# A change to a kernel

A Trainium2 kernel in Tile for eight cores. Each change is traced through the code before it is run; then its result is given, and at the end why.

## The inputs

From the reference program:

~~~python
kernel_name = 'mk_metaformer_d1_conv_nchw256_r4_0c400a'
_drawn_inputs = setup_float32
def setup_float32(seed: int=0):
    np.random.seed(seed)
    _w = jnp.asarray
    def _rec_inputs():
        import jax
        import jax.numpy as jnp
        _gk = jax.random.key(0)
        x = -0.0003957 + 1 * jax.random.normal(jax.random.fold_in(_gk, 1), (16, 64, 56, 56), jnp.float32)
        return x
    x = _rec_inputs()
    def _L0_conv_setup():
        import jax, jax.numpy as jnp
        import numpy as np
        B, C, H, W = (16, 64, 56, 56)
        K = 7
        G = 16
        RR = 4
        CR = C // RR
        EPS = 1e-05
        key = jax.random.key(0)
        ks = jax.random.split(key, 7)
        s1 = 1.0 / np.sqrt(C)
        s2 = 1.0 / np.sqrt(CR)
        return {'x': jax.random.normal(ks[0], (B, C, H, W), jnp.float32), 'w1': jax.random.uniform(ks[1], (CR, C), jnp.float32, -s1, s1), 'b1': jax.random.uniform(ks[2], (CR,), jnp.float32, -s1, s1), 'gamma': jnp.ones((CR,), jnp.float32), 'beta': jnp.zeros((CR,), jnp.float32), 'w2': jax.random.uniform(ks[3], (K * K * G, CR), jnp.float32, -s2, s2), 'b2': jax.random.uniform(ks[4], (K * K * G,), jnp.float32, -s2, s2)}
    _L0_conv_all = _L0_conv_setup()
    _L0_conv_in = {k: v for k, v in _L0_conv_all.items() if k in ('w1', 'b1', 'gamma', 'beta', 'w2', 'b2')}
    del _L0_conv_all
    def _L0_ffn_setup():
        import jax, jax.numpy as jnp
        import numpy as np
        TOP_K = 2
        key = jax.random.key(0)
        ks = jax.random.split(key, 4)
        B, L, D, H, E = (8, 1024, 64, 256, 8)
        s = 0.02
        return {'x': jax.random.normal(ks[0], (B, L, D), jnp.float32), 'Wg': jax.random.normal(ks[1], (D, E), jnp.float32) * s, 'bg': jnp.zeros((E,), jnp.float32), 'W1': jax.random.normal(ks[2], (E, D, H), jnp.float32) * s, 'b1': jnp.zeros((E, H), jnp.float32), 'W2': jax.random.normal(ks[3], (E, H, D), jnp.float32) * s, 'b2': jnp.zeros((E, D), jnp.float32)}
    _L0_ffn_all = _L0_ffn_setup()
    _L0_ffn_in = {k: v for k, v in _L0_ffn_all.items() if k in ('Wg', 'bg', 'W1', 'b1', 'W2', 'b2')}
    del _L0_ffn_all
    return {'x': x, 'L0_conv_w1': _L0_conv_in['w1'], 'L0_conv_b1': _L0_conv_in['b1'], 'L0_conv_gamma': _L0_conv_in['gamma'], 'L0_conv_beta': _L0_conv_in['beta'], 'L0_conv_w2': _L0_conv_in['w2'], 'L0_conv_b2': _L0_conv_in['b2'], 'L0_ffn_Wg': _L0_ffn_in['Wg'], 'L0_ffn_bg': _L0_ffn_in['bg'], 'L0_ffn_W1': _L0_ffn_in['W1'], 'L0_ffn_b1': _L0_ffn_in['b1'], 'L0_ffn_W2': _L0_ffn_in['W2'], 'L0_ffn_b2': _L0_ffn_in['b2']}
def setup_float32(seed=0):
    import zlib
    import numpy as np
    out = dict(_drawn_inputs(seed))
    spreads = {'L0_conv_gamma': (1.0, 0.2),
     'L0_conv_beta': (0.0, 0.1),
     'L0_ffn_bg': (0.0, 0.496),
     'L0_ffn_b1': (0.0, 0.8),
     'L0_ffn_b2': (0.0, 0.368)}
    factors = {'L0_conv_b1': 8.0, 'L0_ffn_Wg': 2.804, 'L0_ffn_W1': 8.0, 'L0_ffn_W2': 7.475}
    for name, (base, spread) in spreads.items():
        noise = np.random.default_rng([zlib.crc32(name.encode()), seed]).standard_normal(out[name].shape)
        drawn = base * np.exp(spread * noise) if base else spread * noise
        out[name] = jnp.asarray(drawn.astype(out[name].dtype))
    for name, factor in factors.items():
        out[name] = (out[name] * factor).astype(out[name].dtype)
    return out
def setup_inputs():
    return {k: jnp.asarray(v).astype(jnp.bfloat16) for k, v in setup_float32(0).items()}
~~~

## The kernel

This version passes the check below.

~~~python
import numpy as np
import concourse.bass as bass
import concourse.tile as tile
from concourse import mybir
BF = mybir.dt.bfloat16
F32 = mybir.dt.float32
HF = mybir.dt.float16
ACT = mybir.ActivationFunctionType
ALU = mybir.AluOpType
AX = mybir.AxisListType
H = W = 56
PX = H * W
NB = 7
TS = 448
STEPS = (4, 8, 8, 8, 8, 8, 8, 4)
NS = len(STEPS)
H0 = [sum(STEPS[:s]) for s in range(NS)]
KK = 17
M7 = 7 * KK
WP = 62
ROW = WP * 128
def input_shard_spec():
    return {"x": (("core_a", "core_b", "hbm"), None, None, None)}
def _consts():
    c = np.zeros((128, 128 + 128 + 64 + 7 + 7 * 91 + 2 * M7 + 16), np.float32)
    o = 0
    blk = np.eye(64) - 1.0 / 64
    c[0:64, 0:64] = blk
    c[64:128, 64:128] = blk
    o = 128
    c[:, o : o + 128] = np.eye(128)
    o = 256
    c[0:64, o : o + 64] = np.eye(64)
    c[64:128, o : o + 64] = np.eye(64)
    o = 320
    for w in range(7):
        c[w * KK : (w + 1) * KK, o + w] = 1.0
    o = 327
    for w in range(7):
        for i in range(7):
            for j in range(7):
                c[i * 7 + j, o + w * 91 + i * 13 + w + j] = 1.0
    o = 327 + 637
    for w in range(7):
        for k in range(KK):
            c[k, o + w * KK + k] = 1.0
    o = 327 + 637 + M7
    for p in range(112):
        h2, wc = divmod(p, 56)
        c[p, o + wc % 7 * KK : o + wc % 7 * KK + KK] = 1.0
        c[p, o + M7 + h2 * 8 + wc // 7] = 1.0
    sel = np.zeros((128, M7), np.float32)
    for w in range(7):
        for v in range(7):
            for k in range(KK):
                sel[w * KK + k, v * KK + k] = 1.0 / 56.0
    return c.astype(np.float16), sel
def kernel(tc: tile.TileContext, ins: dict, outs: list) -> None:
    nc = tc.nc
    x = ins["x"]
    out = outs[0]
    groups = [list(range(8))]
    cnp, selnp = _consts()
    cdram = nc.inline_tensor(cnp, name="k_consts")
    sdram = nc.inline_tensor(selnp, name="k_sel")
    zdram = nc.inline_tensor(np.zeros(8192, np.float16), name="k_zero")
    with (
        tc.tile_pool(name="const", bufs=1) as cp,
        tc.tile_pool(name="big", bufs=1) as bp,
        tc.tile_pool(name="work", bufs=2) as wp,
        tc.tile_pool(name="psum", bufs=1, space=bass.MemoryType.PSUM) as pp,
        tc.tile_pool(name="dram", bufs=1, space=bass.MemoryType.DRAM) as dp,
    ):
        with tc.manual_schedule(engines={mybir.EngineType.PE, mybir.EngineType.Activation, mybir.EngineType.DVE, mybir.EngineType.Pool, mybir.EngineType.SP}):
            V, S, G, P = nc.vector, nc.scalar, nc.gpsimd, nc.tensor
            x_sb = bp.tile([128, PX], BF, name="x_sb")
            xf = x[:, :, :, :].rearrange("i c h w -> (i c) (h w)")
            cst = cp.tile([128, cnp.shape[1]], HF, name="cst")
            S.dma_start(out=cst[:, 0:256], in_=cdram[:, 0:256])
            n = PX // 4
            for q in range(4):
                nc.sync.dma_start(out=x_sb[:, q * n : (q + 1) * n], in_=xf[:, q * n : (q + 1) * n])
            w1t = cp.tile([16, 64], BF, name="w1t")
            S.dma_start(out=w1t[:], in_=ins["L0_conv_w1"][:, :])
            eps_ln = cp.tile([128, 1], F32, name="eps_ln")
            V.memset(eps_ln[:], 1e-6)
            eps_bn = cp.tile([128, 1], F32, name="eps_bn")
            V.memset(eps_bn[:], 1e-5)
            warm = cp.tile([128, 1], F32, name="warm")
            S.activation(warm[:], eps_bn[:], ACT.Sqrt)
            w1m = cp.tile([16, 1], F32, name="w1m")
            w1c = cp.tile([16, 128], HF, name="w1c")
            zt = cp.tile([128, 384], HF, name="zt")
            V.memset(zt[:], 0.0)
            s_w2 = cp.tile([49, 16, KK], BF, name="s_w2")
            sel_f = cp.tile([128, M7], F32, name="sel_f")
            cen = cst[:, 0:128]
            idn = cst[:, 128:256]
            ii = cst[:, 256:320]
            sel7 = cst[:, 320:327]
            selw = cst[0:112, 327 + 637 + M7 : 327 + 637 + 2 * M7]
            msk16 = cst[0:112, 327 + 637 + 2 * M7 : 327 + 637 + 2 * M7 + 16]
            mhalf = cp.tile([128, 8], F32, name="mhalf")
            G.memset(mhalf[:], -0.5)
            wgh = cp.tile([128, 16], HF, name="wgh")
            wglo = cp.tile([128, 16], HF, name="wglo")
            G.memset(wgh[:], 0.0)
            G.memset(wglo[:], 0.0)
            b2bd = cp.tile([16, 128], BF, name="b2bd")
            G.memset(b2bd[:], 0.0)
            w1s = cp.tile([128, 2048], HF, name="w1s")
            w1p = cp.tile([128, 7 * 136], HF, name="w1p")
            V.memset(w1p[:], 0.0)
            tw = cp.tile([128, 16, 128], HF, name="tw")
            V.memset(tw[:], 0.0)
            gb = cp.tile([KK, 2], BF, name="gb")
            V.memset(gb[:, 0:1], 0.0)
            V.memset(gb[:, 1:2], 1.0)
            st = cp.tile([128, 2], F32, name="st")
            V.memset(st[:], 0.0)
            tnt = [cp.tile([128, 4, 2, 64], HF, name=f"tnt{v}") for v in range(2)]
            for v in range(2):
                V.memset(tnt[v][:, :, :, 63:64], 1.0)
            V.tensor_reduce(out=w1m[:], in_=w1t[:], axis=AX.X, op=ALU.add)
            V.tensor_scalar(out=w1m[:], in0=w1m[:], scalar1=1.0 / 64, scalar2=None, op0=ALU.mult)
            V.tensor_tensor(
                out=w1c[:].rearrange("k (i c) -> k i c", i=2), in0=w1t[:].unsqueeze(1).broadcast_to([16, 2, 64]),
                in1=w1m[:].unsqueeze(2).broadcast_to([16, 2, 64]), op=ALU.subtract,
            )
            imt = [bp.tile([128, 8 * 8 * 128], HF, name=f"im{v}") for v in range(2)]
            G.dma_start(out=s_w2[:, :, 0:16], in_=ins["L0_conv_w2"][:, :].rearrange("(t g) k -> t g k", g=16))
            G.dma_start(out=s_w2[:, :, 16:17], in_=ins["L0_conv_b2"][:].rearrange("(t g k) -> t g k", g=16, k=1))
            G.dma_start(out=cst[:, 256:], in_=cdram[:, 256:])
            w1l = cp.tile([128, 2048], BF, name="w1l")
            w1r = cp.tile([128, 2048], BF, name="w1r")
            fw1 = ins["L0_ffn_W1"]
            for i in range(2):
                G.dma_start(
                    out=w1l[64 * i : 64 * i + 64, :].rearrange("c (e h) -> c e h", e=8),
                    in_=fw1[:, :, :].rearrange("e c h -> c e h"),
                )
            last = fw1[:, 63, :]
            G.dma_start(
                out=w1r[:].rearrange("c (e h) -> c e h", e=8),
                in_=bass.AP(last.tensor, last.offset, [[0, 128], [64 * 256, 8], [1, 256]]),
            )
            img_t = dp.tile([WP, WP, 128], HF, name="img_t")
            for a in (0, 59):
                G.dma_start(
                    out=img_t[a : a + 3, :, :].rearrange("w h c -> (w h c)").rearrange("(p f) -> p f", p=128),
                    in_=zt[:, 0:186],
                )
                G.dma_start(out=img_t[3:59, a : a + 3, :].rearrange("w h c -> w (h c)"), in_=zt[0:56, :])
            G.dma_start(out=gb[0:16, 0:1], in_=ins["L0_conv_gamma"][:].rearrange("(k o) -> k o", o=1))
            G.dma_start(out=gb[0:16, 1:2], in_=ins["L0_conv_beta"][:].rearrange("(k o) -> k o", o=1))
            G.dma_start(out=sel_f[:], in_=sdram[:, :])
            wgl = cp.tile([128, 2, 8], BF, name="wgl")
            wgd = cp.tile([128, 8], F32, name="wgd")
            w2s = cp.tile([128, 16, 64], BF, name="w2s")
            G.tensor_tensor(out=w1s[:], in0=w1l[:], in1=w1r[:], op=ALU.subtract)
            xnt = bp.tile([112, 28, 128], HF, name="xnt")
            ss = wp.tile([112, 56], F32, name="ssx", bufs=1)
            sd = wp.tile([112, 56], F32, name="sdx", bufs=1)
            rs = wp.tile([112, 56], F32, name="rsx", bufs=1)
            def center(b, t):
                for j in range(4):
                    q = 4 * b + j
                    P.matmul(t[:112, j * 128 : (j + 1) * 128], x_sb[:, q * 112 : (q + 1) * 112], cen, start=True, stop=True)
                return t[:112, :]
            def hpair():
                t = pp.tile([128, 2, 512], F32, name="cx", tag="h", bufs=2)
                return [t[:, 0, :], t[:, 1, :]]
            def rstd(f):
                S.activation(sd[:, f], ss[:, f], ACT.Sqrt, bias=eps_ln[:112, :], scale=1.0 / 64)
                V.reciprocal(rs[:, f], sd[:, f])
            def normalize(b, t):
                V.tensor_tensor(
                    out=xnt[:, 4 * b : 4 * b + 4, :].rearrange("p j (i c) -> p (j i) c", i=2),
                    in0=t.rearrange("p (g c) -> p g c", c=64),
                    in1=rs[:, 8 * b : 8 * b + 8].unsqueeze(2).broadcast_to([112, 8, 64]),
                    op=ALU.mult,
                )
            def put_img(b0, b1, eng=nc.sync):
                for h2 in range(2):
                    eng.dma_start(
                        out=img_t[3:59, 3 + 8 * b0 + h2 : 3 + 8 * b1 + h2 - 1 : 2, :],
                        in_=xnt[56 * h2 : 56 * h2 + 56, 4 * b0 : 4 * b1, :],
                    )
            def load_im(s, engines=(nc.sync,)):
                rb, h0 = STEPS[s], H0[s]
                im = imt[s % 2]
                for wb in range(8):
                    src = img_t[7 * wb : 7 * wb + 13, h0 : h0 + rb + 6, :]
                    engines[wb % len(engines)].dma_start(
                        out=im[0:91, wb * rb * 128 : (wb + 1) * rb * 128],
                        in_=bass.AP(src.tensor, src.offset, [[128, 7], [ROW, 13], [1, rb * 128]]),
                    )
            for b0, nb, tag in ((0, 2, "h"), (2, 2, "h"), (4, 1, "y"), (5, 1, "y"), (6, 1, "w")):
                if nb == 2:
                    t = pp.tile([128, 2, 512], F32, name="cx", tag="h", bufs=2)
                else:
                    t = pp.tile([128, 1, 512], F32, name="cx1", tag=tag, bufs=2 if tag == "y" else 1)
                for v in range(nb):
                    center(b0 + v, t[:, v, :])
                sq = wp.tile([112, 2, 512], F32, name="sq", bufs=2)
                S.activation(sq[:, 0:nb, :], t[:112, 0:nb, :], ACT.Square)
                V.tensor_reduce(
                    out=ss[:, 8 * b0 : 8 * (b0 + nb)], in_=sq[:, 0:nb, :].rearrange("p b (g c) -> p (b g) c", c=64),
                    axis=AX.X, op=ALU.add,
                )
                if b0 == 0:
                    psw = pp.tile([128, 512], F32, name="psw", tag="m", bufs=1)
                    P.matmul(psw[:, 0:16], w1c[:], idn[0:16, 0:16], start=True, stop=True)
                    V.tensor_copy(
                        w1p[:].rearrange("p (w f) -> p w f", f=136)[:, :, 0:16],
                        psw[:, 0:16].unsqueeze(1).broadcast_to([128, 7, 16]),
                    )
                if b0 == 2:
                    rstd(slice(0, 16))
                    c2 = hpair()
                    t0 = center(0, c2[0])
                    t1 = center(1, c2[1])
                    normalize(0, t0)
                    put_img(0, 1)
            normalize(1, t1)
            put_img(1, 2)
            rstd(slice(16, 56))
            raw = [pp.tile([128, 512], F32, name=f"raw{i}", tag="y", bufs=2) for i in range(2)]
            for w in range(7):
                for i in range(2):
                    P.matmul(
                        raw[i][:M7, 0:TS], w1p[64 * i : 64 * i + 64, w * M7 : (w + 1) * M7],
                        x_sb[64 * i : 64 * i + 64, w : w + 447 * 7 + 1 : 7], start=w == 0, stop=w == 6,
                    )
            load_im(0)
            rexp, rrep, rr, rawsb = [], [], [], []
            for i in range(2):
                a = wp.tile([112, 28, 16], HF, name="rexp")
                V.tensor_tensor(
                    out=a[:], in0=rs[:, i:56:2].unsqueeze(2).broadcast_to([112, 28, 16]),
                    in1=msk16.unsqueeze(1).broadcast_to([112, 28, 16]), op=ALU.mult,
                )
                rexp.append(a)
            for i in range(2):
                a = cp.tile([128, TS], F32, name=f"rawsb{i}")
                S.copy(a[:M7, :], raw[i][:M7, 0:TS])
                rawsb.append(a)
                t = pp.tile([128, 512], F32, name="rrep", tag=("w", "m")[i], bufs=1)
                P.matmul(t[:M7, 0:TS], selw, rexp[i][:].rearrange("p q f -> p (q f)"), start=True, stop=True)
                rrep.append(t)
            for w in range(7):
                ps = pp.tile([128, 512], F32, name="ps_tw", tag="y", bufs=2)
                P.matmul(
                    ps[:91, 0 : 16 * KK], cst[0:49, 327 + w * 91 : 327 + (w + 1) * 91],
                    s_w2[:].rearrange("t g k -> t (g k)"), start=True, stop=True,
                )
                S.copy(tw[0:91, :, w * KK : (w + 1) * KK], ps[:91, 0 : 16 * KK].rearrange("p (g k) -> p g k", g=16))
            bns = cp.tile([128, 2, 6], F32, name="bns")
            for i in range(2):
                V.tensor_tensor(out=rawsb[i][:M7, :], in0=rawsb[i][:M7, :], in1=rrep[i][:M7, 0:TS], op=ALU.mult)
                V.bn_stats(bns[:M7, i, :], rawsb[i][:M7, :])
            mv = cp.tile([128, 2], F32, name="mv")
            V.bn_aggr(mv[:M7, :], bns[:M7, :, :])
            V.tensor_copy(st[:M7, 0:1], mv[:M7, 0:1])
            V.scalar_tensor_tensor(
                out=st[:M7, 1:2], in0=mv[:M7, 0:1], scalar=mv[:M7, 0:1], in1=mv[:M7, 1:2], op0=ALU.mult, op1=ALU.add
            )
            stall = cp.tile([128, 8, 2], F32, name="stall")
            with tc.collective(replica_groups=groups, shared_outs=[stall[:]], sems=1) as cc:
                (recv,) = cc.sems
                inc = cc.remote_dma_broadcast_einops(stall[:], st[:], remote_sem=recv, repeat="R p f -> S p R f")
                cc.wait_inc(recv, inc, acquire=[stall[:]])
            psg = pp.tile([128, 512], F32, name="ps_gb", tag="y", bufs=2)
            P.matmul(psg[:M7, 0:2], cst[0:KK, 327 + 637 : 327 + 637 + M7], gb[:], start=True, stop=True)
            gbr = cp.tile([128, 2], F32, name="gbr")
            V.tensor_copy(gbr[:M7, :], psg[:M7, 0:2])
            load_im(1, (nc.gpsimd, nc.sync))
            c2 = hpair()
            for b in (2, 3):
                normalize(b, center(b, c2[b % 2]))
            wg = ins["L0_ffn_Wg"]
            for i in range(2):
                G.dma_start(out=wgl[64 * i : 64 * i + 64, 0, :], in_=wg[:, :])
            wgrow = wg[63, :]
            G.dma_start(out=wgl[:, 1, :], in_=bass.AP(wgrow.tensor, wgrow.offset, [[0, 128], [1, 8]]))
            for i in range(2):
                G.dma_start(
                    out=w1s[64 * i + 63 : 64 * i + 64, :],
                    in_=ins["L0_ffn_b1"][:, :].rearrange("(o e) h -> o (e h)", o=1),
                )
            for i in range(2):
                G.dma_start(out=b2bd[8 * i : 8 * i + 8, 64 * i : 64 * i + 64], in_=ins["L0_ffn_b2"][:, :])
            for v in range(2):
                z = zdram[0:1]
                G.dma_start(out=imt[v][91:128, :], in_=bass.AP(z.tensor, z.offset, [[0, 37], [1, 8192]]))
            G.dma_start(out=w2s[:], in_=ins["L0_ffn_W2"][:, :, :].rearrange("e (a p) c -> p (e a) c", a=2))
            G.tensor_tensor(out=wgd[:], in0=wgl[:, 0, :], in1=wgl[:, 1, :], op=ALU.subtract)
            for i in range(2):
                p = slice(64 * i, 64 * i + 64)
                f = slice(8 * i, 8 * i + 8)
                G.tensor_copy(wgh[p, f], wgd[p, :])
                G.tensor_tensor(out=wglo[p, f], in0=wgd[p, :], in1=wgh[p, f], op=ALU.subtract)
            for i in range(2):
                G.dma_start(
                    out=wgh[64 * i + 63 : 64 * i + 64, 8 * i : 8 * i + 8],
                    in_=ins["L0_ffn_bg"][:].rearrange("(o e) -> o e", o=1),
                )
            psn = pp.tile([128, 512], F32, name="ps_st", tag="m", bufs=1)
            P.matmul(psn[:M7, 0:16], sel_f[:M7, :], stall[:M7].rearrange("p r f -> p (r f)"), start=True, stop=True)
            bnp = cp.tile([128, 8], F32, name="bnp")
            nv, sdb, rsd, sca, nms, shf = (bnp[:M7, j : j + 1] for j in range(6))
            tot = bnp[:M7, 6:8]
            V.tensor_reduce(out=tot, in_=psn[:M7, 0:16].rearrange("p (r f) -> p f r", f=2), axis=AX.X, op=ALU.add)
            V.scalar_tensor_tensor(out=nv, in0=tot[:, 0:1], scalar=tot[:, 0:1], in1=tot[:, 1:2], op0=ALU.mult, op1=ALU.subtract)
            V.tensor_scalar(out=nv, in0=nv, scalar1=0.0, scalar2=None, op0=ALU.min)
            S.activation(sdb, nv, ACT.Sqrt, bias=eps_bn[:M7, :], scale=-1.0)
            c2 = hpair()
            normalize(4, center(4, c2[0]))
            put_img(2, 5, S)
            V.reciprocal(rsd, sdb)
            V.tensor_tensor(out=sca, in0=gbr[:M7, 0:1], in1=rsd, op=ALU.mult)
            V.tensor_tensor(out=nms, in0=tot[:, 0:1], in1=sca, op=ALU.mult)
            V.tensor_tensor(out=shf, in0=gbr[:M7, 1:2], in1=nms, op=ALU.subtract)
            r_sb = bp.tile([128, 2, TS], F32, name="r_sb")
            for s0 in (0, 1, NS - 1):
                rb = STEPS[s0]
                n = NS - 2 if s0 == 1 else 1
                for i in range(2):
                    f = slice(8 * H0[s0], 8 * (H0[s0] + n * rb))
                    S.activation(
                        r_sb[:M7, i, f].rearrange("p (s w h) -> p s w h", w=8, h=rb),
                        rawsb[i][:M7, f].rearrange("p (s h w) -> p s w h", w=8, h=rb),
                        ACT.Relu, bias=shf, scale=sca,
                    )
            normalize(5, center(5, c2[1]))
            normalize(6, center(6, hpair()[0]))
            put_img(5, 7)
            S.activation(warm[:], eps_bn[:], ACT.Gelu)
            prods, x2s, tns, wts, wbcs, gtss, hss = {}, {}, {}, {}, {}, {}, {}
            def conv(s, j):
                rb = STEPS[s]
                if j == 0:
                    prods[s] = wp.tile([M7, 64, 128], HF, name="prod", bufs=2)
                nc_ = 64 // rb
                i, cb = divmod(j, rb)
                imv = imt[s % 2][:, 0 : 8 * rb * 128].rearrange("p (a c) -> p a c", c=128)
                rv = r_sb[:M7, i, 8 * H0[s] : 8 * (H0[s] + rb)]
                if s < 2:
                    if j % 2 == 1:
                        return
                    y = pp.tile([128, 2, 512], F32, name="yy", tag="h", bufs=2)
                    nb, kr = 2, 91
                else:
                    y = pp.tile([128, 1, 512], F32, name="y", tag="y", bufs=2)
                    nb, kr = 1, 128
                for v in range(nb):
                    yv = y[:, v, :].rearrange("p (a c) -> p a c", c=nc_)
                    for gi in range(nc_ // 4):
                        c0 = nc_ * (cb + v) + 4 * gi
                        P.matmul(
                            yv[:, :, 4 * gi : 4 * gi + 4], tw[0:kr, c0 // 4, :],
                            imv[0:kr, :, 64 * i + c0 : 64 * i + c0 + 4],
                            start=True, stop=True,
                        )
                c0 = 64 * i + nc_ * cb
                ov = prods[s][:, 0 : 8 * rb, c0 : c0 + nb * nc_].rearrange("p a (v c) -> p v a c", v=nb)
                in0 = y[:M7, :, :].rearrange("p v (a c) -> p v a c", c=nc_)
                in1 = rv.unsqueeze(1).unsqueeze(3).broadcast_to([M7, nb, 8 * rb, nc_])
                if (s, j) in ((1, 4), (1, 10)):
                    yt = wp.tile([M7, 2, 512], HF, name="yt", bufs=1)
                    S.copy(yt[:], y[:M7, :, :])
                    in0 = yt[:].rearrange("p v (a c) -> p v a c", c=nc_)
                    G.tensor_tensor(out=ov, in0=in0, in1=in1, op=ALU.mult)
                else:
                    V.tensor_tensor(out=ov, in0=in0, in1=in1, op=ALU.mult)
            chunks = {8: (0, 128, 256, 320), 4: (0, 96)}
            ln = {}
            def combine(s, part):
                rb = STEPS[s]
                if part == 0:
                    ln["px2"] = pp.tile([128, 512], F32, name="px2", tag="m", bufs=1)
                    P.matmul(ln["px2"][:, 0 : W * rb], idn, x_sb[:, W * H0[s] : W * (H0[s] + rb)], start=True, stop=False)
                px2 = ln["px2"]
                for wb in range(4 * part, 4 * part + 4):
                    for h in range(rb):
                        P.matmul(
                            px2[:, h * W + wb * 7 : h * W + wb * 7 + 7], prods[s][:, wb * rb + h, :], sel7[:M7, :],
                            start=False, stop=wb == 7 and h == rb - 1,
                        )
            def x2_copy(s):
                n = W * STEPS[s]
                x2s[s] = wp.tile([128, TS], HF, name="x2", bufs=3)
                S.copy(x2s[s][:, 0:n], ln["px2"][:, 0:n])
            def ln_center(s):
                pc = ln["pc"] = pp.tile([128, 512], F32, name="pc", tag="m", bufs=1)
                for j, o in enumerate(chunks[STEPS[s]]):
                    P.matmul(pc[:, j * 128 : (j + 1) * 128], x2s[s][:, o : o + 128], cen, start=True, stop=True)
            def ln_square(s):
                sq = ln["sq"] = wp.tile([128, 512], F32, name="sq2", bufs=1)
                n = 64 * STEPS[s]
                S.activation(sq[:, 0:n], ln["pc"][:, 0:n], ACT.Square)
            def ln_stats(s):
                ss = wp.tile([128, 8], F32, name="ss")
                n = STEPS[s]
                V.tensor_reduce(
                    out=ss[:, 0:n], in_=ln["sq"][:, 0 : 64 * n].rearrange("p (g c) -> p g c", c=64), axis=AX.X, op=ALU.add
                )
                ve = wp.tile([128, 8], F32, name="ve")
                V.tensor_scalar(out=ve[:, 0:n], in0=ss[:, 0:n], scalar1=1.0 / 64, scalar2=1e-5, op0=ALU.mult, op1=ALU.add)
                ln["rs"] = wp.tile([128, 8], F32, name="rs")
                G.tensor_tensor(out=ln["rs"][:, 0:n], in0=ve[:, 0:n], in1=mhalf[:, 0:n], op=ALU.pow)
            def ln_apply(s):
                tt = tnt[s % 2]
                n = STEPS[s]
                V.tensor_tensor(
                    out=tt[:].rearrange("p j i c -> p (j i) c")[:, 0:n, 0:63],
                    in0=ln["pc"][:].rearrange("p (g c) -> p g c", c=64)[:, 0:n, 0:63],
                    in1=ln["rs"][:, 0:n].unsqueeze(2).broadcast_to([128, n, 63]),
                    op=ALU.mult,
                )
            def ln_back(s):
                tt = tnt[s % 2]
                ptn = ln["ptn"] = pp.tile([128, 512], F32, name="ptn", tag="m", bufs=1)
                for j, o in enumerate(chunks[STEPS[s]]):
                    P.matmul(
                        ptn[:, o : o + 128], tt[:, j, :, :].rearrange("p i c -> p (i c)"), idn,
                        start=True, stop=True,
                    )
            def tn_copy(s):
                tns[s] = wp.tile([128, TS], HF, name="tn", bufs=2)
                n = W * STEPS[s]
                S.copy(tns[s][:, 0:n], ln["ptn"][:, 0:n])
            def gates_mm(s):
                pg = ln["pg"] = pp.tile([128, 512], F32, name="pg", tag="w", bufs=1)
                for j, o in enumerate(chunks[STEPS[s]]):
                    for v, wt in enumerate((wgh, wglo)):
                        P.matmul(
                            pg[:, j * 16 : (j + 1) * 16], tns[s][:, o : o + 128], wt[:],
                            start=v == 0, stop=v == 1,
                        )
            def gtile(s, name, dt=F32, e=8):
                return wp.tile([128, 8, e], dt, name=name)[:, 0 : STEPS[s], :]
            def gates_k(s):
                n = STEPS[s]
                g = ln["g"] = gtile(s, "g")
                V.tensor_copy(g, ln["pg"][:, 0 : 8 * n].rearrange("p (g e) -> p g e", e=8))
            def gates_a(s):
                n = STEPS[s]
                g = ln["g"]
                m1 = ln["m1"] = gtile(s, "m1", e=1)
                V.tensor_reduce(out=m1.rearrange("p g o -> p (g o)"), in_=g, axis=AX.X, op=ALU.max)
                msk = ln["msk"] = gtile(s, "msk")
                V.tensor_tensor(out=msk, in0=g, in1=m1.broadcast_to([128, n, 8]), op=ALU.is_equal)
            def gates_b(s):
                n = STEPS[s]
                g = ln["g"]
                g2 = gtile(s, "g2")
                V.scalar_tensor_tensor(out=g2, in0=ln["msk"], scalar=-1e30, in1=g, op0=ALU.mult, op1=ALU.add)
                m2 = ln["m2"] = gtile(s, "m2", e=1)
                V.tensor_reduce(out=m2.rearrange("p g o -> p (g o)"), in_=g2, axis=AX.X, op=ALU.max)
                sl = ln["sl"] = gtile(s, "sl")
                V.tensor_tensor(out=sl, in0=g, in1=m2.broadcast_to([128, n, 8]), op=ALU.is_ge)
                dm = ln["dm"] = gtile(s, "dm", e=1)
                G.tensor_tensor(out=dm, in0=ln["m1"], in1=m2, op=ALU.subtract)
            def gates_c(s):
                n = STEPS[s]
                th = gtile(s, "th", e=1)
                S.activation(th, ln["dm"], ACT.Tanh, scale=0.5)
                lo = gtile(s, "lo", e=1)
                G.tensor_scalar(out=lo, in0=th, scalar1=-0.5, scalar2=0.5, op0=ALU.mult, op1=ALU.add)
                msk, sl = ln["msk"], ln["sl"]
                G.tensor_tensor(out=msk, in0=msk, in1=th.broadcast_to([128, n, 8]), op=ALU.mult)
                G.tensor_tensor(out=sl, in0=sl, in1=lo.broadcast_to([128, n, 8]), op=ALU.mult)
                wd = ln["wd"] = gtile(s, "wd", HF)
                G.tensor_tensor(out=wd, in0=sl, in1=msk, op=ALU.add)
            def gates_t(s):
                pw = ln["pw"] = pp.tile([128, 512], F32, name="pw", tag="w", bufs=1)
                for j, o in enumerate(chunks[STEPS[s]]):
                    P.matmul(
                        pw[:16, o : o + 128], ln["wd"][:, 2 * j : 2 * j + 2, :].rearrange("p i e -> p (i e)"),
                        idn, start=True, stop=True,
                    )
            def gates_w(s):
                n = W * STEPS[s]
                wt = wts[s] = wp.tile([16, TS], HF, name="wt", bufs=3)
                S.copy(wt[:, 0:n], ln["pw"][:16, 0:n])
                wdr = dp.tile([16, n], HF, name=f"wdr{s}")
                nc.sync.dma_start(out=wdr[:], in_=wt[:, 0:n])
                wbc = wbcs[s] = wp.tile([128, 4, 2, TS], HF, name="wbc", bufs=2)
                for i in range(2):
                    for par in range(2):
                        base = wdr[8 * i + par : 8 * i + par + 7, :]
                        nc.sync.dma_start(
                            out=wbc[64 * par : 64 * par + 64, :, i, 0:n],
                            in_=bass.AP(base.tensor, base.offset, [[0, 64], [2 * n, 4], [1, n]]),
                        )
            def up_mm(s, j):
                n = W * STEPS[s]
                m = TS // n
                ph = pp.tile([128, 2, 512], F32, name="ph", tag="h", bufs=2)
                for u in range(m):
                    c0 = (j * m + u) * 128
                    for i in range(2):
                        P.matmul(
                            ph[:, i, u * n : u * n + n], w1s[64 * i : 64 * i + 64, c0 : c0 + 128],
                            tns[s][64 * i : 64 * i + 64, 0:n], start=True, stop=True,
                        )
                hss[s, j] = ph
            def gelu(s, j):
                n = W * STEPS[s]
                m = TS // n
                hh = wp.tile([128, 2, TS], HF, name="hh", bufs=15)
                S.activation(hh[:], hss[s, j][:, :, 0:TS], ACT.Gelu)
                for u in range(m):
                    hss[s, j * m + u, "h"] = hh[:, :, u * n : u * n + n]
            def down(s, p, i):
                n = W * STEPS[s]
                if i == 0:
                    gtss[s, p] = wp.tile([128, 2, TS], HF, name="gt", bufs=6)
                elif n < TS:
                    return
                py = pp.tile([128, 512], F32, name="py", tag="y", bufs=2) if s >= NS - 3 else pp.tile([128, 512], F32, name="py", tag="w", bufs=1)
                ims_ = (i,) if n == TS else (0, 1)
                for v, im in enumerate(ims_):
                    for ch in range(2):
                        for par in range(2):
                            P.matmul(
                                py[64 * par : 64 * par + 64, v * n : v * n + n], w2s[:, (2 * p + par) * 2 + ch, :],
                                hss[s, 4 * p + 2 * par + ch, "h"][:, im, :], start=ch == 0, stop=ch == 1,
                            )
                V.tensor_tensor(
                    out=gtss[s, p][:, ims_[0] : ims_[-1] + 1, 0:n],
                    in0=py[:, 0:TS].rearrange("p (v n) -> p v n", n=n),
                    in1=wbcs[s][:, p, ims_[0] : ims_[-1] + 1, 0:n], op=ALU.mult,
                )
            def pair_sum(s, q):
                n = W * STEPS[s]
                a, b = gtss[s, 2 * q], gtss[s, 2 * q + 1]
                G.tensor_tensor(out=b[:, :, 0:n], in0=a[:, :, 0:n], in1=b[:, :, 0:n], op=ALU.add)
            evs = {}
            def acc(s):
                n = W * STEPS[s]
                pa = ln["pa"] = pp.tile([128, 512], F32, name="pa", tag="m", bufs=1)
                P.matmul(pa[:, 0:n], idn, x2s[s][:, 0:n], start=True, stop=False)
                P.matmul(pa[:, 0:n], b2bd[:], wts[s][:, 0:n], start=False, stop=False)
                for p in (1, 3) if s < NS - 2 else range(4):
                    for i in range(2):
                        P.matmul(pa[64 * i : 64 * i + 64, 0:n], ii, gtss[s, p][:, i, 0:n], start=False, stop=p == 3)
            def emit(s):
                n = W * STEPS[s]
                ot = wp.tile([128, TS], BF, name="ot", bufs=2)[:, 0:n]
                S.copy(ot, ln["pa"][:, 0:n])
                evt = wp.tile([128, 8 * TS], BF, name="ev", bufs=2)
                ev = evs[s] = evt[:, 0 : 8 * n].rearrange("p (r f) -> p r f", f=n)
                with tc.collective(replica_groups=groups, shared_outs=[ev], sems=1) as cc:
                    (recv,) = cc.sems
                    inc = cc.remote_dma_broadcast_einops(ev, ot, remote_sem=recv, repeat="R p f -> S p R f")
                    cc.wait_inc(recv, inc, acquire=[ev])
            def store(s):
                nc.sync.dma_start(
                    out=out[:, :, H0[s] : H0[s] + STEPS[s], :].rearrange("(r i) c h w -> (i c) r (h w)", i=2), in_=evs[s]
                )
            ev_at = {}
            def at(g, ph, fn, *args):
                ev_at.setdefault((g, ph), []).append((fn, args))
            C, F, E = [], [], []
            g = 0
            for s in range(NS):
                C.append(g)
                g += STEPS[s]
                E.append(g)
            lnorm = dict(comb=((0, "b"), (1, "b")), x2=(1, "z"), cen=(2, "b"), sq=(2, "m"), st=(2, "z"), ap=(4, "z"), bk=(5, "y"), tn=(6, "m"), gm=(7, "b"), gk=(7, "e"), ga=(7, "e"), gb=(7, "z"), gc=(8, "z"), gt=(9, "a"), gw=(9, "m"))
            lfast = dict(comb=((0, "z"), (0, "z")), x2=(0, "z"), cen=(1, "b"), sq=(1, "m"), st=(1, "z"), ap=(2, "z"), bk=(4, "b"), tn=(4, "m"), gm=(5, "b"), gk=(5, "e"), ga=(5, "z"), gb=(5, "z"), gc=(6, "m"), gt=(7, "b"), gw=(7, "m"))
            lsix = dict(lnorm, gt=(10, "a"), gw=(10, "m"))
            chain = dict(x2=x2_copy, cen=ln_center, sq=ln_square, st=ln_stats, ap=ln_apply, bk=ln_back, tn=tn_copy, gm=gates_mm, gk=gates_k, ga=gates_a, gb=gates_b, gc=gates_c, gt=gates_t, gw=gates_w)
            units = {}
            for s in range(NS):
                t, e = (lfast, E[s] + 3) if s == NS - 1 else (lsix if s == NS - 2 else lnorm, E[s])
                for part in range(2):
                    o, ph = t["comb"][part]
                    at(e + o, ph, combine, s, part)
                for k, fn in chain.items():
                    at(e + t[k][0], t[k][1], fn, s)
                f = E[s] + 8 if s < NS - 1 else E[s - 1] + 16
                F.append(f)
                nu = 2 * STEPS[s]
                per = 1 if s == 0 else 2
                for u in range(nu):
                    units.setdefault(f + u // per, []).append((s, u))
                for d in range(8):
                    if s < NS - 2:
                        gd = f + 5 + d
                    elif s == NS - 2:
                        gd = f + 5 + d // 2
                    else:
                        gd = f + 1 + d // 2
                    at(gd, "c", down, s, d // 2, d % 2)
                if s < NS - 2:
                    at(f + 9, "z", pair_sum, s, 0)
                    at(f + 13, "z", pair_sum, s, 1)
                ga = f + 15 if s < NS - 2 else f + 9 if s == NS - 2 else f + 5
                at(ga, "c", acc, s)
                at(ga, "z", emit, s)
                at(ga + 5, "s", store, s)
                for j in range(nu):
                    at(C[s] + j // 2, "k", conv, s, j)
                if s >= 2:
                    at(C[s - 1], "s", load_im, s)
            end = max(g for g, _ in ev_at)
            for g in range(end + 1):
                def run(ph):
                    for fn, args in ev_at.get((g, ph), ()):
                        fn(*args)
                for ph in "sadkbec":
                    run(ph)
                us = units.get(g, [])
                for n, u in enumerate(us):
                    if n == 1:
                        run("m")
                    gelu(*u)
                if len(us) < 2:
                    run("m")
                for u in units.get(g + 1, []):
                    up_mm(*u)
                run("y")
                run("z")
~~~

## The check

Each version is built for the chip and then run in the instruction-level simulator with its race detector on. The run must end, and the outputs must be finite and agree with the reference within bounds. A version can fail by a data race, a semaphore race, a deadlock, NaN or inf, wrong values, a read of memory that it has not written, or a refusal by the build. The simulator fills memory that was never written with NaN and refuses most reads of bytes that still belong to an earlier tile. Tile gives a tile its slot at its first write; tiles of one tag take their slots in the order in which the code first writes them, while other ready work may be reordered; a deadlock over slots is found when the kernel is built.

## Change 1, to the kernel above

~~~diff
--- before.py
+++ after.py
@@ -202,7 +202,7 @@
                     t = pp.tile([128, 1, 512], F32, name="cx1", tag=tag, bufs=2 if tag == "y" else 1)
                 for v in range(nb):
                     center(b0 + v, t[:, v, :])
-                sq = wp.tile([112, 2, 512], F32, name="sq", bufs=2)
+                sq = wp.tile([112, 2, 512], F32, name="sq", bufs=1)
                 S.activation(sq[:, 0:nb, :], t[:112, 0:nb, :], ACT.Square)
                 V.tensor_reduce(
                     out=ss[:, 8 * b0 : 8 * (b0 + nb)], in_=sq[:, 0:nb, :].rearrange("p b (g c) -> p (b g) c", c=64),
@@ -387,10 +387,15 @@
                             px2[:, h * W + wb * 7 : h * W + wb * 7 + 7], prods[s][:, wb * rb + h, :], sel7[:M7, :],
                             start=False, stop=wb == 7 and h == rb - 1,
                         )
+            def evac(s, out, in_):
+                if s >= NS - 2:
+                    V.tensor_copy(out, in_)
+                else:
+                    S.copy(out, in_)
             def x2_copy(s):
                 n = W * STEPS[s]
-                x2s[s] = wp.tile([128, TS], HF, name="x2", bufs=3)
-                S.copy(x2s[s][:, 0:n], ln["px2"][:, 0:n])
+                x2s[s] = wp.tile([128, TS], HF, name="x2", bufs=4)
+                evac(s, x2s[s][:, 0:n], ln["px2"][:, 0:n])
             def ln_center(s):
                 pc = ln["pc"] = pp.tile([128, 512], F32, name="pc", tag="m", bufs=1)
                 for j, o in enumerate(chunks[STEPS[s]]):
@@ -429,7 +434,7 @@
             def tn_copy(s):
                 tns[s] = wp.tile([128, TS], HF, name="tn", bufs=2)
                 n = W * STEPS[s]
-                S.copy(tns[s][:, 0:n], ln["ptn"][:, 0:n])
+                evac(s, tns[s][:, 0:n], ln["ptn"][:, 0:n])
             def gates_mm(s):
                 pg = ln["pg"] = pp.tile([128, 512], F32, name="pg", tag="w", bufs=1)
                 for j, o in enumerate(chunks[STEPS[s]]):
@@ -482,8 +487,8 @@
                     )
             def gates_w(s):
                 n = W * STEPS[s]
-                wt = wts[s] = wp.tile([16, TS], HF, name="wt", bufs=3)
-                S.copy(wt[:, 0:n], ln["pw"][:16, 0:n])
+                wt = wts[s] = wp.tile([16, TS], HF, name="wt", bufs=4)
+                evac(s, wt[:, 0:n], ln["pw"][:16, 0:n])
                 wdr = dp.tile([16, n], HF, name=f"wdr{s}")
                 nc.sync.dma_start(out=wdr[:], in_=wt[:, 0:n])
                 wbc = wbcs[s] = wp.tile([128, 4, 2, TS], HF, name="wbc", bufs=2)
@@ -509,7 +514,7 @@
             def gelu(s, j):
                 n = W * STEPS[s]
                 m = TS // n
-                hh = wp.tile([128, 2, TS], HF, name="hh", bufs=15)
+                hh = wp.tile([128, 2, TS], HF, name="hh", bufs=17)
                 S.activation(hh[:], hss[s, j][:, :, 0:TS], ACT.Gelu)
                 for u in range(m):
                     hss[s, j * m + u, "h"] = hh[:, :, u * n : u * n + n]
@@ -549,7 +554,7 @@
             def emit(s):
                 n = W * STEPS[s]
                 ot = wp.tile([128, TS], BF, name="ot", bufs=2)[:, 0:n]
-                S.copy(ot, ln["pa"][:, 0:n])
+                evac(s + 1, ot, ln["pa"][:, 0:n])
                 evt = wp.tile([128, 8 * TS], BF, name="ev", bufs=2)
                 ev = evs[s] = evt[:, 0 : 8 * n].rearrange("p (r f) -> p r f", f=n)
                 with tc.collective(replica_groups=groups, shared_outs=[ev], sems=1) as cc:
@@ -569,19 +574,19 @@
                 C.append(g)
                 g += STEPS[s]
                 E.append(g)
-            lnorm = dict(comb=((0, "b"), (1, "b")), x2=(1, "z"), cen=(2, "b"), sq=(2, "m"), st=(2, "z"), ap=(4, "z"), bk=(5, "y"), tn=(6, "m"), gm=(7, "b"), gk=(7, "e"), ga=(7, "e"), gb=(7, "z"), gc=(8, "z"), gt=(9, "a"), gw=(9, "m"))
+            lnorm = dict(comb=((0, "b"), (1, "b")), x2=(1, "z"), cen=(2, "b"), sq=(2, "z"), st=(2, "z"), ap=(3, "z"), bk=(4, "y"), tn=(5, "m"), gm=(6, "b"), gk=(6, "e"), ga=(6, "e"), gb=(6, "z"), gc=(7, "m"), gt=(8, "a"), gw=(8, "m"))
             lfast = dict(comb=((0, "z"), (0, "z")), x2=(0, "z"), cen=(1, "b"), sq=(1, "m"), st=(1, "z"), ap=(2, "z"), bk=(4, "b"), tn=(4, "m"), gm=(5, "b"), gk=(5, "e"), ga=(5, "z"), gb=(5, "z"), gc=(6, "m"), gt=(7, "b"), gw=(7, "m"))
-            lsix = dict(lnorm, gt=(10, "a"), gw=(10, "m"))
+            lsix = dict(lnorm, gt=(9, "a"), gw=(9, "m"))
             chain = dict(x2=x2_copy, cen=ln_center, sq=ln_square, st=ln_stats, ap=ln_apply, bk=ln_back, tn=tn_copy, gm=gates_mm, gk=gates_k, ga=gates_a, gb=gates_b, gc=gates_c, gt=gates_t, gw=gates_w)
             units = {}
             for s in range(NS):
-                t, e = (lfast, E[s] + 3) if s == NS - 1 else (lsix if s == NS - 2 else lnorm, E[s])
+                t, e = (lfast, E[s] + 1) if s == NS - 1 else (lsix if s == NS - 2 else lnorm, E[s])
                 for part in range(2):
                     o, ph = t["comb"][part]
                     at(e + o, ph, combine, s, part)
                 for k, fn in chain.items():
                     at(e + t[k][0], t[k][1], fn, s)
-                f = E[s] + 8 if s < NS - 1 else E[s - 1] + 16
+                f = E[s] + 6 if s < NS - 1 else E[s - 1] + 14
                 F.append(f)
                 nu = 2 * STEPS[s]
                 per = 1 if s == 0 else 2
@@ -589,16 +594,16 @@
                     units.setdefault(f + u // per, []).append((s, u))
                 for d in range(8):
                     if s < NS - 2:
-                        gd = f + 5 + d
+                        gd = f + 6 + d
                     elif s == NS - 2:
-                        gd = f + 5 + d // 2
+                        gd = f + 6 + d // 2
                     else:
                         gd = f + 1 + d // 2
                     at(gd, "c", down, s, d // 2, d % 2)
                 if s < NS - 2:
-                    at(f + 9, "z", pair_sum, s, 0)
+                    at(f + 10, "z", pair_sum, s, 0)
                     at(f + 13, "z", pair_sum, s, 1)
-                ga = f + 15 if s < NS - 2 else f + 9 if s == NS - 2 else f + 5
+                ga = f + 20 if s == NS - 4 else f + 16 if s < NS - 2 else f + 10 if s == NS - 2 else f + 5
                 at(ga, "c", acc, s)
                 at(ga, "z", emit, s)
                 at(ga + 5, "s", store, s)
~~~

### Trace

1. The diff, hunk by hunk.
 - Prologue `sq`: bufs 2 to 1.
 - New `evac`: DVE for s ≥ 6, else ACT. It is used in `x2_copy`, `tn_copy`, `gates_w` and `emit` (with s+1).
 - `x2` and `wt`: bufs 3 to 4. `hh`: 15 to 17.
 - `lnorm` from `sq` onward: mostly one trip earlier, with `sq` and `gc` changing phase. `lsix`: `gt` and `gw` at 9.
 - Step 7's chain starts at E+1, not E+3.
 - `f`: E+6, and 66 for step 7.
 - `down`, `pair_sum` 0 and `acc` offsets change, with a special `f + 20` for s = 4.

2. Prologue `sq`. With one slot, each Square waits for the preceding `V.tensor_reduce`. Could ACT and DVE lock? Square for b0=4 needs the b0=2 reduce, which DVE holds before the reciprocal and `normalize(0, t0)`. The reduce needs only the b0=2 Square. No cycle.

3. Space. `hh` grows 2 × 1792 = 3584 B, `x2` 896 and `wt` 896; `sq` shrinks 4096. Net +1280 B.
 - Const about 31,180 B; big 6272+32768+7168+3584 = 49,792 B.
 - Work about 124,864 B (prod 32768, hh 30464, ev 14336, wbc 14336, gt 10752, the rest 22208).
 - Total about 205,840 B, plus under 1.5 KiB of rounding on small tiles. The Trainium skill's SBUF page gives about 208 KiB usable, 212,992 B. It fits with over 5 KiB spare.

4. `evac` operands. `V.tensor_copy` reads one fp32 PSUM tile and writes fp16 or bf16 in SBUF. The PSUM page of the Trainium skill allows VectorE PSUM reads, and its narrow-write rule concerns PSUM outputs only. Legal.

5. Real times. E = 4,12,20,28,36,44,52,56. F = 10,18,26,34,42,50,58,66. The phase order is s,a,d,k,b,e,c, then gelu/m, `up_mm` of g+1, y, z. For lnorm:
 - px2 runs E b to E+1 z; pc E+2 b to E+3 z.
 - ptn runs E+4 y to E+5 m; pg is within E+6.
 - tanh is at E+7 m; pw runs E+8 a to m.
 - In E+2 z, `sq` is appended before `st`, so Square precedes the reduce.
 - First `up_mm` is at g = E+5 after m, so `tns[s]` exists.

6. Tag "m", one slot. Does `acc` land inside another tile's life? Modulo 8 the chain holds 4b–5z, 6b–7z and 0y–1m. `acc` for s = 0..3 falls at 26, 34, 42, 50, all ≡ 2, from c to its `emit` at z. Free.
 - Step 4 at f+16 would be 58, inside step 7's pc (58 b to 59 z); the special case puts it at 62.
 - Step 7: px2 57 z, after `tn_copy(6)` at 57 m; pc 58 b to 59 z; ptn 61 b to m. At 62 the tag is free.
 - The remaining `acc` are at 66, 68 and 71.

7. The shared dictionary `ln`. Does step 7 overwrite step 6's entries? Step 6 has `wd` at 59 m, read by `gates_t` at 61 a; step 7 writes `wd` at 63 m. `pc` of step 6 is read by 55 z and replaced at 58 b. `pw` is 61 then 64. No key is replaced while needed.

8. Tag "w", one slot. At g = E+8, `gates_t` writes pw in phase a, `down` of the previous step takes py in phase c, and pw's reader comes in m. For g=20: `gates_t(1)`, then `down(0,2,0)`, then ACT's copy. Is this a circle? PE stalls in `down` until ACT copies. ACT must first run gelu(1,4), whose `ph` was filled at g=19, ahead of the stall. ACT never waits for the stalled `down` there unless an `hh` slot depends on it, which step 9 tests. From step 5 on, `down` uses "y", and the last conv is at g=55, before 56.

9. `hh`, 17 slots. Unit (s,u) takes the slot of unit (s−1,u−1), freed by `down` with p = (u−1)//4 at F[s]−1+2p (for step 7 at 64+p), phase c. The take is at F[s]+u//2, after c.
 - u=1: freed F−1, taken F.
 - u=5: F+1 against F+2.
 - u=9: F+3 against F+4.
 - u=13: F+5 against F+6.
 - At g=F+2 (the stall in step 8, u=4): needs u=3 of the previous step, p=0, freed F−1. The stalled `down` is not involved.
 - Step 7 u=5..7 need step 6 p=1, freed at 65; taken from 68.
 No gelu waits for a later `down`.

10. `down` against gelu. Pair p needs unit 4p+3, made at f+2p+1; `down` is at f+6+2p. For step 6, p=3 is needed by 67, made at 65. Step 7: made at 66+p, read at 67+p in c. `pair_sum` 0 at f+10 z follows p=1's second half at f+9; `pair_sum` 1 at f+13 z follows `down` at f+13 c.

11. `gt`, six slots. The late `acc(4)` holds (4,1) and (4,3) until 62. `down(5,3,0)` is at 50+12 = 62, also c, and needs a slot: (4,2)'s is free from 55. Which comes first? The list is filled with s=4 before s=5, so `acc(4)` is issued first. Step 6 takes at 64..67: (5,0) freed 60, (4,1) and (4,3) at 62, (5,2) at 63. Step 7 at 67..70: (5,1) and (5,3) 66, (6,0) and (6,1) at 68 for 69 and 70. All earlier.

12. `x2`: written at 5,13,…,53,57. Step 7 at 57 needs `x2[3]`, last read by `acc(3)` at 50. `wt`: step 7 at 64 likewise needs 50. `wbc`: step 6 at 61 needs step 4's downs, ended 55; step 7 at 64 m needs step 5's, ended 63. `tn`: step 7 at 61 needs step 5's, last read at 56.

13. `ev`, two slots. Emits are at 26,34,42,50,62,66,68,71; stores five later in phase s. `emit(6)` at 68 follows `store(4)` at 67; `emit(7)` at 71 z follows `store(5)` at 71 s. A store placed after its successor could hang; none is. Each collective of `emit` keeps its `sems=1` and `wait_inc(..., acquire=[ev])`.

14. Tag "h" overlap. `up_mm` now starts at g=9, while conv of step 1 uses "h" up to g=11. Sequence: y(1,10), ph0, y(1,12), gelu0, ph1, y(1,14), gelu1, ph2. With two slots, y(1,12) waits for y(1,10)'s ACT copy, and ph1 for gelu0. Gelu0 needs ph0, already issued before y(1,12). Every wait points backwards.

15. Weighing. The riskiest access is `down(5,3,0)` taking a `gt` slot in the very phase where `acc(4)` reads (4,1) and (4,3); (4,2)'s slot, free from 55, closes it. The "h" and "m" rearrangements close too, and arithmetic is unchanged apart from the copying engine. A pass is forecast, with leftover doubt about a slot cycle at build.

Verdict before the run: it passes the check (chance of passing: 85 in 100).

### Result

The version passed the check.

## Why change 1 passed

A near version deadlocked:

~~~text
concourse.bass_interp.DeadlockException: Deadlock detected!
Tile x2_2602 (needed by I-2603, InstTensorCopy from kernel.py::392) is waiting for a slot of tag 'x2' (without tag= or offset=, a tile's tag is its name) of pool 'work' (bufs=3); all of that tag's slots are held by x2_1741, x2_2097, x2_2453.
If the tiles on a line above must be live at the same time, raise bufs= for their tag or give some of them another tag.
Core 0, ins I-2614, InstMatmult from kernel.py::402 deadlocked waiting for instruction I-2603, InstTensorCopy from kernel.py::392 to complete in instruction I-2614
[cut]
~~~

From that version to this one:

~~~diff
--- before.py
+++ after.py
@@ -395,5 +395,5 @@
             def x2_copy(s):
                 n = W * STEPS[s]
-                x2s[s] = wp.tile([128, TS], HF, name="x2", bufs=3)
+                x2s[s] = wp.tile([128, TS], HF, name="x2", bufs=4)
                 evac(s, x2s[s][:, 0:n], ln["px2"][:, 0:n])
             def ln_center(s):
@@ -488,5 +488,5 @@
             def gates_w(s):
                 n = W * STEPS[s]
-                wt = wts[s] = wp.tile([16, TS], HF, name="wt", bufs=3)
+                wt = wts[s] = wp.tile([16, TS], HF, name="wt", bufs=4)
                 evac(s, wt[:, 0:n], ln["pw"][:16, 0:n])
                 wdr = dp.tile([16, n], HF, name=f"wdr{s}")
~~~

The code decides this. `ga = f + 20 if s == NS - 4` puts `acc(4)` at trip 62, where it makes the last read of `x2s[4]`. Starting step 7's chain at `E[s] + 1` puts `x2_copy(7)` at trip 57. Tiles of steps 4, 5 and 6 are therefore all live when step 7 asks for one.

With `bufs=4`, step 7 takes the slot of `x2s[3]`, last read by `acc(3)` at trip 50. PE issued that read long before.

The near version had three slots. Its message says `x2_2602`, wanted by an `InstTensorCopy`, waits while three tiles hold the tag. The message does not print the steps, but they are 4, 5 and 6. Only steps 6 and 7 copy `x2` on VectorE, and step 6 would need only the slot of `x2s[3]`, which `acc(3)` at 50 frees ahead of `x2_copy(6)` at 53. PE was stopped at I-2614, the `InstMatmult` of `ln_center(7)` at trip 58 (the hunk puts `def x2_copy(s):` at line 395, so line 402 is the matmul of `ln_center`), waiting for I-2603. The matmul of `acc(4)` that would free the slot stands behind it on PE at 62. This is a circle.

The second differing line, `wt`, is not needed for this. `gates_w(7)` runs at 64, after `acc(4)`, so three slots would already serve there (not run alone).

On a chip. No chip run of this version is shown, and a pass in the simulator leaves that open.

The trace in hindsight. The forecast was right. Step 12 decided it: step 7 "at 57 needs `x2[3]`, last read by `acc(3)` at 50", which is the read that four slots bring in reach.

Step 3 is false in "the rest 22208": those work tiles sum to 24,224 B, so work is 126,880 B and the total 207,852 B. That leaves about 5,000 B before rounding, so "over 5 KiB spare" fails. The build accepted the space.

Step 9 is false for step 1 in "Unit (s,u) takes the slot of unit (s−1,u−1)": step 0 has only 8 units, so (1,9) takes (0,0) and (1,15) takes (0,6), freed at 22 and taken at 25. Its conclusion holds.

Step 10 is false for step 0 in "Pair p needs unit 4p+3": a unit there makes two chunks, so pair p needs unit 2p+1. With one unit per trip that is also made at f+2p+1, so the conclusion holds.

The doubt about a slot cycle at build is settled by the pass.

To carry over. When a change delays a tile's last reader and brings a later tile of the same tag forward, count the tiles live at the later tile's first write, and check whether the freeing read stands behind that write's consumer on an in-order queue.
